# A change to a kernel

A Trainium2 kernel in raw Bass. Each change is traced through the code before it is run; then its result is given, and at the end why.

## The inputs

From the reference program:

~~~python
kernel_name = 'mk_adaln_ffn_d2_seqx_r8_19e266'
~~~

The reference program's inputs, by name, type and shape:

~~~text
x: float32 [16, 128, 128]
fside_BxSxS_0: float32 [16, 128, 128]
itok_B_18_1004: int32 [16]
itok_B_0_2: int32 [16]
L0_cond_Wq: float32 [128, 128]
L0_cond_bq: float32 [128]
L0_cond_Wk: float32 [128, 128]
L0_cond_bk: float32 [128]
L0_cond_Wv: float32 [128, 128]
L0_cond_bv: float32 [128]
L0_cond_Wo: float32 [128, 128]
L0_cond_bo: float32 [128]
L0_cond_b_prev: float32 [1, 1, 128]
L0_cond_b_self: float32 [1, 1, 128]
L0_ffn_gate_w: float32 [128, 24]
L0_ffn_gate_b: float32 [24]
L0_ffn_w1: float32 [24, 128, 512]
L0_ffn_b1: float32 [24, 512]
L0_ffn_w2: float32 [24, 512, 128]
L0_ffn_b2: float32 [24, 128]
L1_cond_W1: float32 [128, 32]
L1_cond_b1: float32 [32]
L1_cond_v: float32 [32]
L1_ffn_gate_w: float32 [8, 128]
L1_ffn_w_gate: float32 [8, 128, 176]
L1_ffn_w_up: float32 [8, 128, 176]
L1_ffn_w_down: float32 [8, 176, 128]
L1_ffn_sw_gate: float32 [128, 352]
L1_ffn_sw_up: float32 [128, 352]
L1_ffn_sw_down: float32 [352, 128]
~~~

## The kernel

This version passes the check below. Parts that the changes do not touch are left out, as marked.

~~~python
from contextlib import ExitStack
import concourse.bass as bass
from concourse import mybir
ALU = mybir.AluOpType
ACT = mybir.ActivationFunctionType
AX_X = mybir.AxisListType.X
F32 = mybir.dt.float32
BF16 = mybir.dt.bfloat16
I32 = mybir.dt.int32
U32 = mybir.dt.uint32
P = 128
B = 16
H = 16
DH = P // H
NG, NJ = 4, 4
SCALE = float(DH) ** -0.5
# ... lines 17 to 30 stand in the diff
NSH = [(0, 128), (128, 128), (256, 96)]
NS1 = len(NSH)
# ... lines 33 to 48 stand in the diff
            return ctx.enter_context(nc.sbuf_tensor(name, shape, dt))
        def bank(name):
            return ctx.enter_context(nc.psum_tensor(name, [P, 512], F32))
        def sem(name):
            return ctx.enter_context(nc.semaphore(name))
        banks = [bank(f"bank{i}") for i in range(8)]
        ident = sb("ident", [P, P])
        identb = sb("identb", [P, P], BF16)
        before = sb("before", [P, P], BF16)
# ... lines 58 to 63 left out
        region_of = sb("region_of", [P, E0])
# ... lines 65 to 70 left out
        is_pre = sb("is_pre", [P, B])
        is_post = sb("is_post", [P, B])
        is_cloze = sb("is_cloze", [P, B])
# ... lines 74 to 76 left out
        prebias = sb("prebias", [P, P])
        postbias = sb("postbias", [P, P])
        clozebias = sb("clozebias", [P, P])
        poolbias = sb("poolbias", [P, B, P])
# ... lines 81 to 87 stand in the diff
        boB = sb("boB", [P, P])
        gate0 = sb("gate0", [P, E0])
# ... lines 90 to 102 left out
        xin = [sb(f"xin{i}", [P, P]) for i in range(2)]
        fin = [sb(f"fin{i}", [P, P]) for i in range(2)]
# ... lines 105 to 111 stand in the diff
        v32 = [t[:, NJ:2 * NJ, :].rearrange("p j (a c) -> p (j a) c", c=32) for t in qexp]
        oT = qexp[0][:, 2 * NJ:3 * NJ, :].rearrange("p g q -> p (g q)")
        kexp = [t[:, 3 * NJ:4 * NJ, :] for t in qexp]
# ... lines 115 to 124 left out
        pT = [sb(f"pT{i}", [P, NJ * P]) for i in range(2)]
        den, rec = sb("den", [P, H]), sb("rec", [P, H])
        t1, t2 = sb("t1", [P, P]), sb("t2", [P, P])
# ... lines 128 to 134 stand in the diff
        topf = sb("topf", [P, 2])
        picked = [sb(f"picked{i}", [P, E0], BF16) for i in range(2)]
        onehot = sb("onehot", [P, B, 2, E0])
# ... lines 138 to 141 left out
        slotf = sb("slotf", [P, B, 2])
        slots = [sb(f"slots{i}", [P, 2], U32) for i in range(2)]
        gelu_warm = sb("gelu_warm", [P, 1])
        g1, g2, eg = sb("g1", [P, B]), sb("g2", [P, B]), sb("eg", [P, B])
        ntf = sb("ntf", [P, E0])
        nti = sb("nti", [P, E0], I32)
        incl, excl = sb("incl", [P, E0]), sb("excl", [P, E0])
        below, under = sb("below", [P, E0]), sb("under", [P, E0])
        ej, tj = sb("ej", [P, 1]), sb("tj", [P, 1])
        table = sb("table", [P, 2])
        table_i = sb("table_i", [1, P], I32)
# ... lines 153 to 179 stand in the diff
        x2 = part(0, 4).rearrange("p (b d) -> p b d", b=B)
        x2T = part(4)
# ... lines 182 to 184 left out
        sc_, rs_ = sb("sc_", [P, BLK]), sb("rs_", [P, BLK])
# ... lines 186 to 193 stand in the diff
        top1 = sb("top1", [P, BLK, 8])
        topi1 = sb("topi1", [P, BLK, 8], U32)
# ... lines 196 to 229 left out
        pool_const = sem("pool_const")
# ... lines 231 to 266 left out
        attT_ready = sem("attT_ready")
# ... lines 268 to 286 stand in the diff
        chain_m = sem("chain_m")
# ... lines 288 to 290 left out
        chain_c = sem("chain_c")
        carried = sem("carried")
        chain_x = sem("chain_x")
        table_ready = sem("table_ready")
# ... lines 295 to 301 stand in the diff
        xT_in_ps = sem("xT_in_ps")
        xT_ready = sem("xT_ready")
        hid_in_ps = sem("hid_in_ps")
        gelu_done = sem("gelu_done")
        y_in_ps = sem("y_in_ps")
        y_ready = sem("y_ready")
        y_out = [sem(f"y_out{r}") for r in ring]
        gathered = [sem(f"gathered{i}") for i in range(2)]
        xr_in = [sem(f"xr_in{i}") for i in range(2)]
        x2_ready = sem("x2_ready")
# ... lines 312 to 322 left out
        filled = sem("filled")
# ... lines 324 to 337 left out
        yy_in = [sem(f"yy_in{k}") for k in range(NB)]
# ... lines 339 to 342 left out
        psY, psZ, psX, psO = banks[4:8]
        ps_ks, ps_k = psY[:, 0:P], psY[:, P:2 * P]
        OW = H * (DH + 1)
        ps_o, ps_self = psY[:, 0:OW], psY[:, OW:OW + H]
        ps_rank, ps_tot = (psY[:, OW + H + E0 * k:OW + H + E0 * (k + 1)] for k in range(2))
# ... lines 348 to 359 stand in the diff
        def pipeline(eng, step):
            for i in range(LEAD):
                step(i, i % 2, i // 2)
            with eng.Fori(LEAD // 2, B // 2) as n:
                for p in range(2):
                    step(2 * n + p, p, n)
            for i in range(B, STEPS):
                step(i, i % 2, i // 2)
        def known(i):
            return type(i) is int
        def active(i, lag):
            return not known(i) or 0 <= i - lag < B
        def upto(v):
            return min(v, B) if known(v) else v
        def atleast(eng, s, v):
            if not known(v) or v > 0:
                eng.wait_ge(s, v)
        def carry(eng):
            eng.sem_inc(carried, 1)
        block = ctx.enter_context(nc.Block())
        @block.sync
        def _(sp):
            def load(i, p, n):
                if known(i) and i >= B:
                    return
                if not known(i) or i >= 2:
                    sp.wait_ge(x_in_ps, i - 1)
                sp.dma_start(xin[p][:, :], a["x"][bass.ds(i, 1)].rearrange("o t d -> (o t) d")).then_inc(s_in[p], 16)
                sp.dma_start(fin[p][:, :], a["fside_BxSxS_0"][bass.ds(i, 1)].rearrange("o t d -> (o t) d")).then_inc(s_in[p], 16)
# ... lines 389 to 395 left out
            sp.dma_start(lens_i[:, :], a["itok_B_18_1004"].unsqueeze(0).broadcast_to([P, B])).then_inc(w_att, 16)
            sp.dma_start(wv[:, :], a["L0_cond_Wv"]).then_inc(w_att, 16)
            load(1, 1, 0)
            sp.dma_start(types_i[:, :], a["itok_B_0_2"].unsqueeze(0).broadcast_to([P, B])).then_inc(w_rest, 16)
            sp.dma_start(wo[:, :], a["L0_cond_Wo"]).then_inc(w_rest, 16)
            sp.dma_start(cols[:, 6:7], a["L0_cond_bv"].unsqueeze(1)).then_inc(w_rest, 16)
            sp.dma_start(cols[:, 4:5], a["L0_cond_bo"].unsqueeze(1)).then_inc(w_rest, 16)
            sp.dma_start(cols[0:A1, 5:6], a["L1_cond_b1"].unsqueeze(1)).then_inc(w_rest, 16)
# ... lines 404 to 413 stand in the diff
            sp.dma_start(vcol[:, :], a["L1_cond_v"].unsqueeze(1)).then_inc(w_l1, 16)
# ... lines 415 to 419 left out
            sp.dma_start(wsg[:, :], a["L1_ffn_sw_gate"]).then_inc(w_l1, 16)
# ... lines 421 to 430 stand in the diff
                                 a["L0_ffn_w2"][bass.ds(e + k, 1)].rearrange("o p f -> (o p) f")).then_inc(w2_in, 16)
# ... lines 432 to 468 stand in the diff
            xs1_j = xs1_dram.rearrange("(m p) d -> m p d", p=P)
            for j in range(TILES1):
# ... lines 471 to 474 left out
                sp.dma_start(xt1[r][:, :], xs1_j[bass.ds(m, 1)].rearrange("o p d -> (o p) d")).then_inc(xt1_in[r], 16)
# ... lines 476 to 486 left out
        def _(pool):
            g = nc.gpsimd
            def select(t, op, pattern, base, mult, fill):
                return g.affine_select(out=t, in_=t, compare_op=op, fill=fill, base=base, pattern=pattern,
                                       channel_multiplier=mult)
            steps = [0]
            def done(ins):
                steps[0] += 1
                ins.then_inc(pool_const, 1)
                pool.wait_ge(pool_const, steps[0])
            done(g.memset(ident[:, :], 0.0))
            done(select(ident[:, :], ALU.not_equal, [[-1, P]], 0, 1, 1.0))
            done(g.memset(ind[:, :], SCALE))
            done(select(ind[:, :], ALU.is_ge, [[-DH, H]], 0, 1, 0.0))
# ... lines 501 to 507 stand in the diff
            done(g.memset(before[:, :], 1.0))
            done(select(before[:, :], ALU.is_gt, [[1, P]], 0, -1, 0.0))
            done(g.iota(iota_e[:, :], pattern=[[1, E0]], base=0, channel_multiplier=0, allow_small_or_imprecise_dtypes=True))
# ... lines 511 to 537 stand in the diff
                if known(i) and i == 1:
                    pool.wait_ge(rows_masked, 1)
                    pool.wait_ge(chain_c, 7)
                atleast(pool, a_in_ps, 4 * (i - 2))
                pool.wait_ge(kA_ready, i)
                g.tensor_tensor(kexp[1 - p], kA[:, :].unsqueeze(1).broadcast_to([P, NG, P]),
                                rowmask[:, :].unsqueeze(2).broadcast_to([P, NG, P]), ALU.mult).then_inc(kexp_ready, 1)
# ... lines 545 to 603 stand in the diff
                for t in range(BLK):
                    b = BLK * k + t
# ... lines 606 to 616 stand in the diff
                pool.wait_ge(yb1_ready, j + 1)
                pool.wait_ge(xt1_in[r], 16 * (j // RING1 + 1))
                g.indirect_dma_start(ys1_dram, bass.IndirectOffsetOnAxis(ap=xt1[r][:, P:P + 1].bitcast(U32), axis=0),
                                     yb1[r][:, :], None, bounds_check=YS1 - 1, oob_is_err=False).then_inc(y1_sent[r], 16)
        @block.tensor
        def _(pe):
            pe.wait_ge(w_att, 16 * 8)
            pe.wait_ge(pool_const, FIRST_CONSTS)
# ... lines 625 to 660 left out
            def step(i, p, n):
# ... lines 662 to 718 left out
                if active(i, 0):
# ... lines 720 to 722 left out
                    pe.transpose(ps_xf[:, P:2 * P], fin[p][:, :], ident[:, :]).then_inc(x_in_ps, 1)
                if active(i, 4):
                    pe.wait_ge(mid_read, i)
                    pe.wait_ge(aT_ready, i - 3)
                    pe.matmul(ps_a, attT[p][:, :], wo[:, :], start=True, stop=True)
                    pe.matmul(ps_lg, aT[p][:, :], gate0[:, :], start=True, stop=True).then_inc(y_in_ps, 1)
            pipeline(pe, step)
# ... lines 730 to 739 stand in the diff
            pe.wait_ge(plan_ready, 1)
# ... lines 741 to 747 stand in the diff
                for c in range(C0):
                    if not first or r > 0:
                        pe.wait_ge(gelu_done, C0 * (j - 1) + (c + 1))
                    pe.matmul(banks[c][:, 0:P], w1[r][:, c * P:(c + 1) * P], xT[r % 2][:, :], start=True, stop=True).then_inc(hid_in_ps, 1)
            def down(j, r):
                e = pe.value_load(table_i[0:1, bass.ds(j, 1)], min_val=0, max_val=E0 - 1)
                for c in range(C0):
                    pe.wait_ge(gelu_done, C0 * j + (c + 1))
# ... lines 756 to 905 left out
        def _(act):
# ... lines 907 to 928 left out
            def step(i, p, n):
# ... lines 930 to 967 left out
                if active(i, 1):
                    if known(i) and i == 1:
                        act.wait_ge(v_zeroed, 2)
                        act.wait_ge(chain_c, 5)
# ... lines 972 to 978 left out
            act.wait_ge(gap_exp, 1)
# ... lines 980 to 990 stand in the diff
                    for c in range(C0):
                        act.wait_ge(hid_in_ps, C0 * j + (c + 1))
                        if c == 0:
                            if not first or r >= 2:
# ... lines 995 to 1006 stand in the diff
                    act.wait_ge(f_pe, FRONT_PE * k + 1)
# ... lines 1008 to 1057 left out
        def _(dve):
# ... lines 1059 to 1064 left out
                def add(self, ins):
                    self.k += 1
                    assert self.k <= self.per
                    ins.then_inc(self.s, 1)
                def link(self, ins):
                    self.add(ins)
                    dve.wait_ge(self.s, self.base + self.k)
# ... lines 1072 to 1111 left out
            def below_maximum(i, p, g):
# ... lines 1113 to 1124 left out
                    v.tensor_tensor(*least).then_inc(top_ready, 1)
                else:
# ... lines 1127 to 1133 stand in the diff
                sl = slotf[:, bass.ds(b, 1), :].rearrange("p o k -> p (o k)")
                cr.start(b)
                cr.k = 2
                cr.join()
                cr.link(v.tensor_tensor(rank[:, :], rank[:, :], region_of[:, :], ALU.add))
# ... lines 1139 to 1145 stand in the diff
                if not active(i, 5):
# ... lines 1147 to 1158 left out
                v.tensor_tensor(picked[1 - p][:, :], onehot[:, bass.ds(b, 1), 0, :].rearrange("p o e -> p (o e)"),
                                onehot[:, bass.ds(b, 1), 1, :].rearrange("p o e -> p (o e)"), ALU.add).then_inc(picks_ready, 1)
            def step(i, p, n):
                hd = lambda t: t[:, :].rearrange("p (h d) -> p h d", h=H)
                if known(i) and i == 1:
                    types_constants()
                    dve.wait_ge(pool_const, CONSTS)
                if active(i, 5):
# ... lines 1167 to 1175 stand in the diff
                    dve.wait_ge(v_ready, i - 2)
                    v.tensor_tensor(hd(t1), hd(vs[1 - p]), ws[1 - p][:, :].unsqueeze(2).broadcast_to([P, H, DH]), ALU.mult).then_inc(t1_ready, 1)
                pick_stages(i, p)
                if active(i, 1):
# ... lines 1180 to 1183 left out
                    v.scalar_tensor_tensor(out=kA[:, :], in0=ps_k, scalar=ps_k[:, 0:1],
                                           in1=valid[:, bass.ds(i - 1, 1), :].rearrange("p o k -> p (o k)"),
                                           op0=ALU.subtract, op1=ALU.mult).then_inc(kA_ready, 1)
# ... lines 1187 to 1214 left out
                if active(i, 2):
# ... lines 1216 to 1218 left out
                    v.tensor_tensor(sm[:, :], mm[:, :], nself[p][:, :], ALU.subtract).then_inc(shift_ready, 1)
            pipeline(dve, step)
            ct = Chain(chain_t, 40)
# ... lines 1222 to 1225 left out
            ct.link(v.tensor_scalar(nti[:, :], held[:, :], float(P - 1), None, ALU.add))
# ... lines 1227 to 1233 stand in the diff
            ct.link(v.tensor_reduce(tj[:, :], under[:, :], AX_X, ALU.max))
# ... lines 1235 to 1260 stand in the diff
            v.engine_nop().then_inc(gT_ready, 1)
            nl = dve.value_load(rounds[0:1, 0:1], min_val=MIN_TILES // RING - 1, max_val=MAX_TILES // RING - 1)
            def take_xT(j, r, first):
                dve.wait_ge(xT_in_ps, j + 1)
                if not first or j >= 2:
                    dve.wait_ge(hid_in_ps, C0 * (j - 1))
                v.tensor_copy(xT[r % 2][:, :], banks[4 + r % 2][:, 0:P]).then_inc(xT_ready, 1)
            def take_y(j, r, n):
# ... lines 1269 to 1274 stand in the diff
                first = known(n) and n == 0
                for r in ring:
                    j = RING * n + r
# ... lines 1278 to 1287 left out
            pc, pd, pr = (banks[6], banks[4]), (banks[7], banks[5]), (banks[0], banks[1])
            cx = Chain(chain_x, 1000)
            dve.wait_ge(pool_const, ALL_CONSTS)
# ... lines 1291 to 1314 stand in the diff
                v.tensor_tensor(x2[:, blk, :], mix2[:, :, :], a_all[:, blk, :], ALU.add).then_inc(x2_ready, 1)
            def cond(k, stage):
                bp, ba = BACK_PE * k, BACK_ACT * k
                c, d = pc[k % 2], pd[k % 2]
                blk = slice(BLK * k, BLK * (k + 1))
                if stage == 1:
                    dve.wait_ge(f_pe, FRONT_PE * k + 3)
                    cx.link(v.tensor_tensor(ms[:, :, :], c[:, :].rearrange("p (b l) -> p b l", b=BLK), poolbias[:, blk, :], ALU.add))
                    v.tensor_reduce(nm[:, :], ms[:, :, :], AX_X, ALU.max, negate=True).then_inc(f_dve, 1)
# ... lines 1324 to 1374 left out
            def shared_sum(k):
                blk = slice(BLK * k, BLK * (k + 1))
# ... lines 1377 to 1440 left out
            for k in range(NB):
                blk = slice(BLK * k, BLK * (k + 1))
# ... lines 1443 to 1452 left out
def kernel(**inputs):
# ... lines 1454 to 1458 left out
    arrays, aps = {}, {}
# ... lines 1460 to 1463 left out
    for name in _INS:
        v = _np.ascontiguousarray(laid[name])
# ... lines 1466 to 1476 stand in the diff
~~~

## The check

Each version is built for the chip and then run in the instruction-level simulator with its race detector on. The run must end, and the outputs must be finite and agree with the reference within bounds. A version can fail by a data race, a semaphore race, a deadlock, NaN or inf, wrong values, a read of memory that it has not written, or a refusal by the build. The simulator fills memory that was never written with NaN and refuses most reads of bytes that still belong to an earlier tile.

## Change 1, to the kernel above

~~~diff
--- before.py
+++ after.py
@@ -17,14 +17,15 @@
 BIG = 1.0e30
 E0, F0 = 24, 512
 C0 = F0 // P
-RUNS = B + 1
+RUNS = B
 REGION = RUNS * P
 RING = 4
 PAD_TILES = RING - 1
-ZERO_TILES = 12
 MIN_TILES = B * P * 2 // P
 MAX_TILES = B * P * 2 // P + E0 + PAD_TILES + 1
-YROWS = MAX_TILES * P
+XS0_TILES = E0 * RUNS
+FR8 = 8
+SLAB = 32
 E1, F1 = 8, 176
 FS = 2 * F1
 FR = F1 - P
@@ -33,16 +34,15 @@
 RW = P + 2
 TILES1 = B * P * 2 // P + E1
 RING1 = 10
-FILL_TILES = 14
-FILLS = 10
-XS_TILES = FILLS * FILL_TILES
+XS_TILES = E1 * RUNS
+FILLS = XS_TILES // FR8
 YS1 = B * P * 2
 A1 = 32
 ROUTE_SCALE = 2.5
 BLK = 4
 NB = B // BLK
 W = BLK * P
-def attention_moe_kernel(nc, a, out, at_dram, ids_dram, ys_dram, xs1_dram, ys1_dram):
+def attention_moe_kernel(nc, a, out, xs0_dram, ys_dram, xs1_dram, ys1_dram):
     ctx = ExitStack()
     with ctx:
         def sb(name, shape, dt=F32):
@@ -81,7 +81,6 @@
         aux = sb("aux", [P, (B + E0) * P])
         term = aux[:, 0:B * P].rearrange("p (b l) -> p b l", b=B)
         b2_all = aux[:, B * P:(B + E0) * P].rearrange("p (e d) -> p e d", e=E0)
-        zrow = sb("zrow", [P, P])
         ones_e = sb("ones_e", [P, E0])
         wq, wk, wv, wo = (sb(n, [P, P]) for n in ("wq", "wk", "wv", "wo"))
         cols = sb("cols", [P, 7])
@@ -105,7 +104,7 @@
         xfT = [sb(f"xfT{i}", [P, 2 * P]) for i in range(2)]
         kA = sb("kA", [P, P])
         qb, prod = (sb(n, [P, P]) for n in ("qb", "prod"))
-        valid = poolbias
+        valid = sb("valid", [P, B, P])
         cself, cdiff = sb("cself", [P, 1]), sb("cdiff", [P, 1])
         qexp = [sb(f"qexp{i}", [P, H, P]) for i in range(2)]
         ones_h = sb("ones_h", [P, H, 1])
@@ -128,7 +127,8 @@
         att = [sb(f"att{i}", [P, P]) for i in range(2)]
         attT = [sb(f"attT{i}", [P, P]) for i in range(2)]
         aT = [sb(f"aT{i}", [P, P]) for i in range(2)]
-        a_all = sb("a_all", [P, B, P])
+        rows = [sb(f"rows{k}", [P, B, RW]) for k in range(2)]
+        a_all = rows[0][:, :, 0:P]
         lg = sb("lg", [P, E0])
         top8 = sb("top8", [P, 8])
         topi = sb("topi", [P, 8], U32)
@@ -153,27 +153,18 @@
         rounds_f = sb("rounds_f", [P, 1])
         rounds_i = sb("rounds_i", [P, 1], I32)
         rounds = sb("rounds", [P, 1], I32)
-        tile_list = sb("tile_list", [P, 1], U32)
-        tile_ids = sb("tile_ids", [P, P])
-        tile_rows = sb("tile_rows", [P, P], U32)
-        tok = [sb(f"tok{i}", [P, 1]) for i in range(2)]
-        row_r = [sb(f"row_r{r}", [P, 1], U32) for r in range(RING)]
-        ybase = sb("ybase", [P, E0])
-        ysel = sb("ysel", [P, B, 2, E0])
-        yoff = sb("yoff", [P, B, 2])
-        yslotf = sb("yslotf", [P, B, 2])
-        yslot = sb("yslot", [P, B * 2], U32)
+        place_i = sb("place_i", [1, P], I32)
+        idr = [sb(f"idr{r}", [P, 1], U32) for r in range(RING)]
         ring = range(RING)
-        xt = [sb(f"xt{r}", [P, P]) for r in ring]
+        xt = [sb(f"xt{r}", [P, RW]) for r in ring]
         w1 = [sb(f"w1_{r}", [P, F0 + C0]) for r in ring]
         w2_all = sb("w2_all", [P, E0, C0 * P])
         xT = [sb(f"xT{i}", [P, P]) for i in range(2)]
         hT = [sb(f"hT{i}", [P, C0, P]) for i in range(2)]
         yb = [sb(f"yb{r}", [P, P]) for r in ring]
-        y1 = [qexp[0][:, BLK * i:BLK * (i + 1), :] for i in range(2)]
-        y2 = [qexp[0][:, BLK * (2 + i):BLK * (3 + i), :] for i in range(2)]
+        yv = [qexp[0][:, 2 * BLK * i:2 * BLK * (i + 1), :].rearrange("p (b k) d -> p b k d", k=2) for i in range(2)]
         mix1, mix2, ms, pe_ = (qexp[1][:, BLK * i:BLK * (i + 1), :] for i in range(4))
-        xr = [sb(f"xr{i}", [P, BLK, P]) for i in range(2)]
+        xr = [t[:, :].rearrange("p (b d) -> p b d", b=BLK) for t in pT]
         yy = [qexp[i // 2][:, 2 * BLK * (i % 2):2 * BLK * (i % 2 + 1), :].rearrange("p (b k) d -> p b k d", k=2) for i in range(NB)]
         late = w2_all[:, :, :].rearrange("p e f -> p (e f)")
         part = lambda n, m=1: late[:, W * n:W * (n + m)]
@@ -186,8 +177,7 @@
         pn = part(5).rearrange("p (b d) -> p b d", b=BLK)
         pnT = part(6)
         plT = [part(7 + i) for i in range(2)]
-        rows = [sb(f"rows{k}", [P, B, RW]) for k in range(2)]
-        fill = sb("fill", [P, RW])
+        fill = sb("fill", [P, FR8, RW])
         l8 = sb("l8", [P, BLK, E1])
         ls10, e10 = (sb(n, [P, BLK, E1 + 2]) for n in ("ls10", "e10"))
         z8 = sb("z8", [P, BLK])
@@ -268,19 +258,12 @@
         aT_in_ps = sem("aT_in_ps")
         aT_ready = sem("aT_ready")
         a_ready = sem("a_ready")
-        a_stored = sem("a_stored")
-        tok_next = sem("tok_next")
-        listed = sem("listed")
         logits_in_ps = sem("logits_in_ps")
         picks_ready = sem("picks_ready")
         rank_in_ps = sem("rank_in_ps")
         slots_ready = sem("slots_ready")
-        scattered = sem("scattered")
-        zeroed = sem("zeroed")
-        rows_in = sem("rows_in")
-        rows_in_ps = sem("rows_in_ps")
-        rows_ready = sem("rows_ready")
-        copied = sem("copied")
+        scattered = [sem(f"scattered{i}") for i in range(2)]
+        filled0 = [sem(f"filled0_{t}") for t in range(RUNS)]
         xt_in = [sem(f"xt_in{r}") for r in range(RING)]
         chain_q = sem("chain_q")
         chain_n = sem("chain_n")
@@ -295,7 +278,6 @@
         table_in_ps = sem("table_in_ps")
         plan_ready = sem("plan_ready")
         gap_exp = sem("gap_exp")
-        yslot_ready = sem("yslot_ready")
         biases_in = sem("biases_in")
         w2_in = sem("w2_in")
         tile_in = [sem(f"tile_in{r}") for r in ring]
@@ -348,12 +330,13 @@
         ps_a, ps_lg = psY[:, 208:208 + P], psY[:, 336:336 + E0]
         ps_v, ps_vs, ps_q = (psZ[:, i * P:(i + 1) * P] for i in range(3))
         ps_xf, ps_att, ps_aT = psX[:, 0:256], psX[:, 256:384], psX[:, 384:512]
-        FIRST_CONSTS = 8
-        CONSTS = 18
-        ALL_CONSTS = CONSTS + 20
+        FIRST_CONSTS = 7
+        CONSTS = 15
+        FILL_CONSTS = CONSTS + 6
+        PIECES = 5 * NB
+        ALL_CONSTS = FILL_CONSTS + 16 + PIECES
         CHAIN_TYPES = 13
         STEPS = B + 6
-        STORES = B + 6
         FRONT_PE, FRONT_ACT, BACK_PE, BACK_ACT, BACK_DVE = 3, 3, 5, 4, 5
         LEAD = 8
         LOADS = 6
@@ -404,10 +387,6 @@
             for dst, ap, n in ((boB, a["L0_cond_bo"], P), (gate0bB, a["L0_ffn_gate_b"], E0)):
                 sp.dma_start(dst[:, :], ap.unsqueeze(0).broadcast_to([P, n])).then_inc(w_rest, 16)
             sp.dma_start(gate0[:, :], a["L0_ffn_gate_w"]).then_inc(w_rest, 16)
-            sp.wait_ge(pool_const, FIRST_CONSTS)
-            for part in range(RUNS * E0 // (P // 2)):
-                sp.dma_start(ids_dram[(P // 2) * part:(P // 2) * (part + 1), :], zrow[0:P // 2, :]).then_inc(listed, 16)
-            sp.dma_start(ids_dram[(P // 2) * (part + 1):, :], zrow[0:RUNS * E0 % (P // 2), :]).then_inc(listed, 16)
             for i in range(2, LOADS):
                 load(i, i % 2, i // 2)
             sp.dma_start(w1c[:, :], a["L1_cond_W1"]).then_inc(w_l1, 16)
@@ -421,10 +400,13 @@
             sp.dma_start(wsu[:, :], a["L1_ffn_sw_up"]).then_inc(w_l1, 16)
             for c, (f, m) in enumerate(NSH):
                 sp.dma_start(wsd[0:m, c, :], a["L1_ffn_sw_down"][f:f + m, :]).then_inc(w_l1, 16)
-            def store(i):
-                sp.wait_ge(a_ready, i - 5)
-                sp.dma_start(at_dram[bass.ds(i - 6, 1)].rearrange("o t d -> (o t) d"),
-                             a_all[:, bass.ds(i - 6, 1), :].rearrange("p o d -> p (o d)")).then_inc(a_stored, 16)
+            xs0_t = xs0_dram.rearrange("(e t c r) d -> t c e (r d)", t=RUNS, c=SLAB, r=P // SLAB)
+            fills = fill[0:SLAB, 0:P // SLAB, :].rearrange("c r d -> c (r d)").unsqueeze(1).broadcast_to([SLAB, E0, P // SLAB * RW])
+            def fill0(t):
+                sp.dma_start(xs0_t[bass.ds(t, 1)].rearrange("o c e f -> (o c) e f"), fills).then_inc(filled0[t], 16)
+            xs1_t = xs1_dram.rearrange("(g p r) d -> g p (r d)", p=P, r=FR8)
+            def fill1(g):
+                sp.dma_start(xs1_t[bass.ds(g, 1)].rearrange("o p f -> (o p) f"), fill[:, :, :].rearrange("p r d -> p (r d)")).then_inc(filled, 16)
             def keep_w2(e):
                 for k in range(2):
                     sp.dma_start(w2_all[:, bass.ds(e + k, 1), :].rearrange("p o f -> p (o f)"),
@@ -432,37 +414,57 @@
             for i in range(4, LOADS):
                 keep_w2(2 * (i - 4))
             sp.dma_start(b2_all, a["L0_ffn_b2"].unsqueeze(0).broadcast_to([P, E0, P])).then_inc(biases_in, 16)
-            sp.wait_ge(pool_const, ALL_CONSTS)
-            xs1_t = xs1_dram.rearrange("(g m p) d -> g p m d", p=P, m=FILL_TILES)
-            with sp.Fori(LOADS // 2, B // 2) as n:
-                for p in range(2):
-                    load(2 * n + p, p, n)
-                    store(2 * n + p)
-                    keep_w2(4 * n + (2 * p - 8))
-                    sp.dma_start(xs1_t[bass.ds(2 * n + (p - LOADS), 1)].rearrange("o p m d -> (o p) m d"),
-                                 fill[:, :].unsqueeze(1).broadcast_to([P, FILL_TILES, RW])).then_inc(filled, 16)
-            ys_t = ys_dram.rearrange("(j p) d -> p j d", p=P)
-            for i in range(B, STORES):
-                store(i)
-                for j in range((i - B) * ZERO_TILES, MAX_TILES, 3 * ZERO_TILES) if i < B + 3 else ():
-                    sp.dma_start(ys_t[:, j:j + ZERO_TILES, :], zrow[:, :].unsqueeze(1).broadcast_to([P, ZERO_TILES, P])).then_inc(zeroed, 16)
+            sp.wait_ge(pool_const, FILL_CONSTS)
+            for t in range(3):
+                fill0(t)
+            for i in range(LOADS, B):
+                load(i, i % 2, i // 2)
+                keep_w2(2 * (i - 4))
+                fill0(i - 3)
+                fill1(i - LOADS)
+            for t in range(B - 3, B):
+                fill0(t)
+            for g in range(B - LOADS, FILLS):
+                fill1(g)
             sp.wait_ge(plan_ready, 1)
             nl = sp.value_load(rounds[0:1, 0:1], min_val=MIN_TILES // RING - 1, max_val=MAX_TILES // RING - 1)
             w1_d = a["L0_ffn_w1"]
-            def load_tile(j, r, wait):
-                if wait is not None:
-                    sp.wait_ge(gelu_done, C0 * wait)
-                e = sp.value_load(table_i[0:1, bass.ds(j, 1)], min_val=0, max_val=E0 - 1)
-                sp.dma_start(w1[r][:, :], w1_d[bass.ds(e, 1)].rearrange("o d f -> (o d) f")).then_inc(tile_in[r], 16)
+            xs0_j = xs0_dram.rearrange("(m p) d -> m p d", p=P)
+            def tile_place(j):
+                return sp.value_load(place_i[0:1, bass.ds(j, 1)], min_val=0, max_val=XS0_TILES - 1)
+            def load_weights(m, r):
+                sp.dma_start(w1[r][:, :], w1_d[bass.ds(m // RUNS, 1)].rearrange("o d f -> (o d) f")).then_inc(tile_in[r], 16)
+            def load_rows(m, r):
+                sp.dma_start(xt[r][:, :], xs0_j[bass.ds(m, 1)].rearrange("o p d -> (o p) d")).then_inc(xt_in[r], 16)
+            places = [tile_place(r) for r in ring]
             for r in ring:
-                load_tile(r, r, None)
+                load_weights(places[r], r)
+            for p in range(2):
+                sp.wait_ge(scattered[p], 32 * (B // 2))
+            for r in ring:
+                load_rows(places[r], r)
             with sp.Fori(1, nl + 1) as n:
                 for r in ring:
-                    load_tile(RING * n + r, r, RING * n + (r - RING + 1))
+                    m = tile_place(RING * n + r)
+                    sp.wait_ge(gelu_done, C0 * (RING * n + (r - RING + 1)))
+                    load_weights(m, r)
+                    sp.wait_ge(y_ready, RING * n + (r - RING + 1))
+                    load_rows(m, r)
+            m = tile_place(RING * nl + RING)
+            sp.wait_ge(y_ready, RING * nl + 1)
+            load_rows(m, 0)
+            ys_b = ys_dram.rearrange("(b t k) d -> t b k d", t=P, k=2)
+            def load_block(k):
+                blk = slice(BLK * k, BLK * (k + 1))
+                sp.dma_start(xr[k % 2][:, :, :], a["x"][blk].rearrange("b t d -> t b d")).then_inc(xr_in[k % 2], 16)
+                if k == 0:
+                    for r in ring:
+                        sp.wait_ge(y_out[r], nl * 16 + 16)
+                sp.dma_start(yv[k % 2], ys_b[:, blk, :, :]).then_inc(gathered[k % 2], 16)
             for k in range(NB):
                 if k >= 2:
                     sp.wait_ge(x2_ready, k - 1)
-                sp.dma_start(xr[k % 2][:, :, :], a["x"][BLK * k:BLK * (k + 1)].rearrange("b t d -> t b d")).then_inc(xr_in[k % 2], 16)
+                load_block(k)
             sp.wait_ge(plan1_ready, 1)
             sp.wait_ge(filled, 16 * FILLS)
             sp.wait_ge(rows_sent, 16 * 2 * B)
@@ -501,7 +503,6 @@
             done(select(ind[:, :], ALU.is_ge, [[DH, H]], DH - 1, -1, 0.0))
             done(g.iota(iota_p[:, :], pattern=[[0, 1]], base=0, channel_multiplier=1, allow_small_or_imprecise_dtypes=True))
             done(g.iota(iota_k[:, :], pattern=[[1, P]], base=0, channel_multiplier=0, allow_small_or_imprecise_dtypes=True))
-            done(g.memset(zrow[:, :], 0.0))
             assert steps[0] == FIRST_CONSTS
             done(g.tensor_copy(identb[:, :], ident[:, :]))
             done(g.memset(onesb[:, :], 1.0))
@@ -511,27 +512,39 @@
             done(g.iota(region_of[:, :], pattern=[[REGION, E0]], base=0, channel_multiplier=0, allow_small_or_imprecise_dtypes=True))
             done(g.memset(held[:, :], 0.0))
             done(g.memset(ones_e[:, :], 1.0))
-            for i in range(2):
-                done(g.iota(tok[i][:, :], pattern=[[0, 1]], base=i * P, channel_multiplier=1, allow_small_or_imprecise_dtypes=True))
             assert steps[0] == CONSTS
-            def second_layer_constants(i):
+            across = lambda t: t[:, :].unsqueeze(1).broadcast_to([P, BLK, P])
+            along = lambda t, blk: t[:, blk].unsqueeze(2).broadcast_to([P, BLK, P])
+            def later_constants(i):
                 if i == 0:
+                    done(g.memset(fill[:, :, :], 0.0))
+                    done(g.iota(fill[:, :, P:P + 1].bitcast(U32), pattern=[[0, FR8], [0, 1]], base=YS1, channel_multiplier=1))
+                    for k in range(2):
+                        done(g.memset(rows[k][:, :, P + 1:P + 2], 0.0))
+                        done(g.iota(rows[k][:, :, P:P + 1].bitcast(U32), pattern=[[2 * P, B], [0, 1]], base=k, channel_multiplier=2))
+                    assert steps[0] == FILL_CONSTS
+                if i == 1:
                     done(g.memset(prebias[:, :], 0.0))
                     done(select(prebias[:, :], ALU.is_ge, [[-1, P]], 0, 1, -BIG))
                     done(g.memset(postbias[:, :], 0.0))
                     done(select(postbias[:, :], ALU.is_ge, [[1, P]], 0, -1, -BIG))
                     done(g.memset(clozebias[:, :], 0.0))
                     done(select(clozebias[:, :], ALU.not_equal, [[-1, P]], 0, 1, -BIG))
-                if i == 1:
-                    for k in range(2):
-                        done(g.iota(rows[k][:, :, P:P + 1].bitcast(U32), pattern=[[2 * P, B], [0, 1]], base=k, channel_multiplier=2))
-                    done(g.memset(fill[:, :], 0.0))
-                    done(g.iota(fill[:, P:P + 1].bitcast(U32), pattern=[[0, 1]], base=YS1, channel_multiplier=1))
+                if i == 2:
                     for t in range(8):
                         done(g.memset(pow8[0:1, t:t + 1], float(8 ** t)))
                     done(g.iota(region1[:, :], pattern=[[REGION, E1]], base=0, channel_multiplier=0, allow_small_or_imprecise_dtypes=True))
                     done(g.iota(held1[:, :], pattern=[[REGION, E1]], base=0, channel_multiplier=0, allow_small_or_imprecise_dtypes=True))
-                    assert steps[0] == ALL_CONSTS
+                if 3 <= i < 3 + NB:
+                    if i == 3:
+                        pool.wait_ge(chain_c, CHAIN_TYPES)
+                    blk = slice(BLK * (i - 3), BLK * (i - 2))
+                    done(g.tensor_tensor(poolbias[:, blk, :], across(prebias), along(is_pre, blk), ALU.mult))
+                    for mask, kind in ((postbias, is_post), (clozebias, is_cloze)):
+                        done(g.tensor_tensor(term[:, blk, :], across(mask), along(kind, blk), ALU.mult))
+                        done(g.tensor_tensor(poolbias[:, blk, :], poolbias[:, blk, :], term[:, blk, :], ALU.add))
+                    if i == 2 + NB:
+                        assert steps[0] == ALL_CONSTS
             def expand(i, p):
                 if not active(i, 1):
                     return
@@ -545,59 +558,30 @@
                 pool.wait_ge(qb_ready, i)
                 g.tensor_tensor(qexp[1 - p][:, 0:NJ, :], qb[:, :].unsqueeze(1).broadcast_to([P, NJ, P]),
                                 headmask[:, :].unsqueeze(2).broadcast_to([P, NJ, P]), ALU.mult).then_inc(qexp_pool, 1)
-            def dispatch(i, p, n):
+            def dispatch(i, p):
                 if active(i, 6):
                     pool.wait_ge(slots_ready, i - 5)
-                    if known(i) and i == 6:
-                        pool.wait_ge(listed, 16 * (RUNS * E0 // (P // 2) + 1))
+                    pool.wait_ge(filled0[i - 6], 16)
                     carry(pool)
                     for k in range(2):
-                        g.indirect_dma_start(ids_dram.rearrange("r (t o) -> (r t) o", o=1), bass.IndirectOffsetOnAxis(ap=slots[p][:, k:k + 1], axis=0),
-                                             tok[p][:, :], None).then_inc(scattered, 16)
+                        g.indirect_dma_start(xs0_dram, bass.IndirectOffsetOnAxis(ap=slots[p][:, k:k + 1], axis=0),
+                                             rows[k][:, i - 6, :], None).then_inc(scattered[p], 16)
                 expand(i, p)
-                if known(i):
-                    second_layer_constants(i)
-                if active(i, 6):
-                    pool.wait_ge(scattered, 32 * (i - 5))
-                    carry(pool)
-                    g.tensor_scalar(tok[p][:, :], tok[p][:, :], float(2 * P), None, ALU.add).then_inc(tok_next, 1)
-                    pool.wait_ge(tok_next, i - 5)
-            pipeline(pool, dispatch)
+                later_constants(i)
+            for i in range(STEPS):
+                dispatch(i, i % 2)
+            def send_result(j, r):
+                pool.wait_ge(y_ready, j + 1)
+                carry(pool)
+                g.indirect_dma_start(ys_dram, bass.IndirectOffsetOnAxis(ap=idr[r][:, 0:1], axis=0),
+                                     yb[r][:, :], None, bounds_check=YS1 - 1, oob_is_err=False).then_inc(y_out[r], 16)
             pool.wait_ge(plan_ready, 1)
-            pool.wait_ge(scattered, 32 * B)
-            g.indirect_dma_start(tile_ids[:, :], None, ids_dram,
-                                 bass.IndirectOffsetOnAxis(ap=tile_list[:, 0:1], axis=0)).then_inc(rows_in, 16)
-            def gather_tile(j, r, wait):
-                if wait is not None:
-                    pool.wait_ge(xT_in_ps, wait)
-                g.tensor_copy(row_r[r][:, :], tile_rows[:, bass.ds(j, 1)]).then_inc(copied, 1)
-                pool.wait_ge(copied, j + 1)
-                carry(pool)
-                g.indirect_dma_start(xt[r][:, :], None, at_dram.rearrange("b t d -> (b t) d"),
-                                     bass.IndirectOffsetOnAxis(ap=row_r[r][:, 0:1], axis=0)).then_inc(xt_in[r], 16)
-            pool.wait_ge(rows_ready, 1)
-            pool.wait_ge(a_stored, 16 * B)
+            nl = pool.value_load(rounds[0:1, 0:1], min_val=MIN_TILES // RING - 1, max_val=MAX_TILES // RING - 1)
             for r in ring:
-                gather_tile(r, r, None)
-            nl = pool.value_load(rounds[0:1, 0:1], min_val=MIN_TILES // RING - 1, max_val=MAX_TILES // RING - 1)
+                send_result(r, r)
             with pool.Fori(1, nl + 1) as n:
                 for r in ring:
-                    gather_tile(RING * n + r, r, RING * n + (r - RING + 1))
-            gather_tile(RING * nl + RING, 0, RING * nl + 1)
-            for r in ring:
-                pool.wait_ge(y_out[r], 16)
-            pool.wait_ge(yslot_ready, 1)
-            for r in ring:
-                pool.wait_ge(y_out[r], nl * 16 + 16)
-            carry(pool)
-            def collect(k):
-                if k >= 2:
-                    pool.wait_ge(x2_ready, k - 1)
-                for t in range(BLK):
-                    for s, y in ((0, y1), (1, y2)):
-                        n = 2 * (BLK * k + t) + s
-                        g.indirect_dma_start(y[k % 2][:, t, :], None, ys_dram,
-                                             bass.IndirectOffsetOnAxis(ap=yslot[:, n:n + 1], axis=0)).then_inc(gathered[k % 2], 16)
+                    send_result(RING * n + r, r)
             def send_rows(k):
                 pool.wait_ge(b_act, BACK_ACT * k + 3)
                 pool.wait_ge(b_dve, BACK_DVE * k + 5)
@@ -606,11 +590,7 @@
                     for s in range(2):
                         g.indirect_dma_start(xs1_dram, bass.IndirectOffsetOnAxis(ap=places1[:, b, s:s + 1], axis=0),
                                              rows[s][:, b, :], None).then_inc(rows_sent, 16)
-            collect(0)
-            collect(1)
             for k in range(NB):
-                if k + 2 < NB:
-                    collect(k + 2)
                 send_rows(k)
             for j in range(TILES1):
                 r = j % RING1
@@ -730,10 +710,10 @@
             pe.wait_ge(table_ready, 1)
             pe.wait_ge(mid_read, B + 4)
             pe.wait_ge(a_ready, B)
-            pe.transpose(psY[0:1, 0:P], table[:, 0:1], ident[:, :]).then_inc(table_in_ps, 1)
+            for k in range(2):
+                m = pe.transpose(psY[0:1, k * P:(k + 1) * P], table[:, k:k + 1], ident[:, :])
+            m.then_inc(table_in_ps, 1)
             pe.wait_ge(aT_ready, B)
-            pe.wait_ge(rows_in, 16)
-            pe.transpose(psX[:, 0:P], tile_ids[:, :], ident[:, :]).then_inc(rows_in_ps, 1)
             pe.wait_ge(v_ready, B)
             pe.wait_ge(w_l1, 16 * 12)
             pe.transpose(psZ[:, 0:E1], gate1[:, :], ident[0:E1, 0:E1]).then_inc(gT_in_ps, 1)
@@ -741,7 +721,7 @@
             nl = pe.value_load(rounds[0:1, 0:1], min_val=MIN_TILES // RING - 1, max_val=MAX_TILES // RING - 1)
             def transpose_tile(j, r, n):
                 pe.wait_ge(xt_in[r], 16 * (n + 1))
-                pe.transpose(banks[4 + r % 2][:, 0:P], xt[r][:, :], ident[:, :]).then_inc(xT_in_ps, 1)
+                pe.transpose(banks[4 + r % 2][:, 0:P], xt[r][:, 0:P], ident[:, :]).then_inc(xT_in_ps, 1)
             def up(j, r, n, first):
                 pe.wait_ge(tile_in[r], 16 * (n + 1))
                 pe.wait_ge(xT_ready, j + 1)
@@ -980,11 +960,6 @@
             s.activation(gelu_warm[:, :], eg[:, 0:1], ACT.Gelu)
             act.wait_ge(plan_ready, 1)
             nl = act.value_load(rounds[0:1, 0:1], min_val=MIN_TILES // RING - 1, max_val=MAX_TILES // RING - 1)
-            ys_t = ys_dram.rearrange("(j p) d -> j p d", p=P)
-            act.wait_ge(zeroed, 16 * (MAX_TILES // ZERO_TILES))
-            def send(j, r):
-                act.wait_ge(y_ready, j + 1)
-                act.dma_start(ys_t[bass.ds(j, 1)].rearrange("o p d -> (o p) d"), yb[r][:, :]).then_inc(y_out[r], 16)
             def round_of_tiles(n, first):
                 for r in ring:
                     j = RING * n + r
@@ -995,12 +970,9 @@
                                 act.wait_ge(t_in_ps, RING * n + (r - 1))
                         s.activation(hT[r % 2][:, c, :], banks[c][:, 0:P], ACT.Gelu,
                                      bias=w1[r][:, F0 + c:F0 + c + 1]).then_inc(gelu_done, 1)
-                    if r > 0 or not first:
-                        send(j - 1, (r - 1) % RING)
             round_of_tiles(0, True)
             with act.Fori(1, nl + 1) as n:
                 round_of_tiles(n, False)
-            send(nl * RING + (RING - 1), RING - 1)
             pc, pd, pr = (banks[6], banks[4]), (banks[7], banks[5]), (banks[0], banks[1])
             def front(k, stage):
                 if stage == 0:
@@ -1127,7 +1099,7 @@
                     cm.link(v.tensor_tensor(*least))
                     atleast(dve, pT_in_ps, 4 * b + (g - 1))
                     v.tensor_tensor(ps[0][:, :, :], view, ofg(ntop).unsqueeze(2).broadcast_to([P, NG, P]), ALU.add).then_inc(sub_done, 1)
-            def slot_stages(i, p):
+            def slot_stages(i, p, n):
                 if not active(i, 6):
                     return
                 b = i - 6
@@ -1139,7 +1111,7 @@
                 cr.link(v.tensor_tensor(rsel[:, :, :], onehot[:, bass.ds(b, 1), :, :].rearrange("p o k e -> p (o k) e"),
                                         rank[:, :].unsqueeze(1).broadcast_to([P, 2, E0]), ALU.mult))
                 cr.link(v.tensor_reduce(sl, rsel[:, :, :], AX_X, ALU.add))
-                atleast(dve, scattered, 32 * (i - 7))
+                atleast(dve, scattered[p], 32 * (n - 3))
                 carry(dve)
                 v.tensor_copy(slots[p][:, :], sl).then_inc(slots_ready, 1)
             def pick_stages(i, p):
@@ -1167,9 +1139,11 @@
                     cl.start(i - 5)
                     dve.wait_ge(y_in_ps, i - 4)
                     cl.add(v.tensor_tensor(lg[:, :], ps_lg, gate0bB[:, :], ALU.add))
-                    v.tensor_tensor(a_all[:, bass.ds(i - 5, 1), :].rearrange("p o d -> p (o d)"), ps_a, boB[:, :], ALU.add).then_inc(a_ready, 1)
+                    for k in range(2):
+                        m = v.tensor_tensor(rows[k][:, bass.ds(i - 5, 1), 0:P].rearrange("p o d -> p (o d)"), ps_a, boB[:, :], ALU.add)
+                    m.then_inc(a_ready, 1)
                 below_maximum(i, p, 0)
-                slot_stages(i, p)
+                slot_stages(i, p, n)
                 below_maximum(i, p, 1)
                 if active(i, 3):
                     dve.wait_ge(ws_ready, i - 2)
@@ -1227,7 +1201,6 @@
             ct.link(v.tensor_scalar(nti[:, :], nti[:, :], 7, None, ALU.arith_shift_right))
             ct.link(v.tensor_copy(ntf[:, :], nti[:, :]))
             ct.link(v.tensor_tensor_scan(incl[:, :], ones_e[:, :], ntf[:, :], 0.0, ALU.mult, ALU.add))
-            ct.add(v.tensor_tensor(excl[:, :], incl[:, :], ntf[:, :], ALU.subtract))
             ct.link(v.tensor_scalar(below[:, :], incl[:, :], iota_p[:, 0:1], None, ALU.is_le))
             ct.add(v.tensor_reduce(ej[:, :], below[:, :], AX_X, ALU.add))
             ct.link(v.tensor_tensor(under[:, :], below[:, :], incl[:, :], ALU.mult))
@@ -1235,26 +1208,18 @@
             ct.link(v.tensor_tensor(tj[:, :], iota_p[:, :], tj[:, :], ALU.subtract))
             ct.link(v.scalar_tensor_tensor(out=tj[:, :], in0=ej[:, :], scalar=float(RUNS), in1=tj[:, :], op0=ALU.mult, op1=ALU.add))
             ct.add(v.tensor_scalar(table[:, 0:1], ej[:, :], float(E0 - 1), None, ALU.min))
-            ct.add(v.tensor_scalar(tile_list[:, :], tj[:, :], float(E0 * RUNS - 1), None, ALU.min))
+            ct.add(v.tensor_scalar(table[:, 1:2], tj[:, :], float(XS0_TILES - 1), None, ALU.min))
             ct.link(v.tensor_scalar(rounds_i[:, :], incl[:, E0 - 1:E0], -1.0, None, ALU.add))
             v.engine_nop().then_inc(table_ready, 1)
             ct.add(v.tensor_scalar(rounds[:, :], rounds_i[:, :], 2, None, ALU.arith_shift_right))
             dve.wait_ge(table_in_ps, 1)
+            ct.add(v.tensor_copy(place_i[:, :], psY[0:1, P:2 * P]))
             ct.link(v.tensor_copy(table_i[:, :], psY[0:1, 0:P]))
             v.engine_nop().then_inc(plan_ready, 1)
             dve.wait_ge(gap_exp, 1)
             ct.link(v.tensor_scalar(g1[:, :], eg[:, :], 1.0, None, ALU.add))
             ct.link(v.reciprocal(g1[:, :], g1[:, :]))
             ct.link(v.tensor_tensor(g2[:, :], g1[:, :], eg[:, :], ALU.mult))
-            ct.link(v.scalar_tensor_tensor(out=ybase[:, :], in0=excl[:, :], scalar=float(P), in1=region_of[:, :], op0=ALU.mult, op1=ALU.subtract))
-            ct.link(v.tensor_tensor(ysel[:, :, :, :].rearrange("p b k e -> p (b k) e"), onehot[:, :, :, :].rearrange("p b k e -> p (b k) e"),
-                                    ybase[:, :].unsqueeze(1).broadcast_to([P, 2 * B, E0]), ALU.mult))
-            ct.link(v.tensor_reduce(yoff[:, :, :].rearrange("p b k -> p (b k)"), ysel[:, :, :, :].rearrange("p b k e -> p (b k) e"), AX_X, ALU.add))
-            ct.link(v.tensor_tensor(yslotf[:, :, :], slotf[:, :, :], yoff[:, :, :], ALU.add))
-            ct.link(v.tensor_copy(yslot[:, :], yslotf[:, :, :].rearrange("p b k -> p (b k)")))
-            v.engine_nop().then_inc(yslot_ready, 1)
-            dve.wait_ge(rows_in_ps, 1)
-            v.tensor_copy(tile_rows[:, :], psX[:, 0:P]).then_inc(rows_ready, 1)
             dve.wait_ge(gT_in_ps, 1)
             ct.add(v.tensor_copy(gate1T[:, :], psZ[:, 0:E1]))
             ct.link(v.tensor_scalar(vB[:, :], onesb[0:A1, :], vcol[:, 0:1], None, ALU.mult))
@@ -1269,6 +1234,7 @@
                 e = dve.value_load(table_i[0:1, bass.ds(j, 1)], min_val=0, max_val=E0 - 1)
                 dve.wait_ge(t_in_ps, j + 1)
                 atleast(dve, y_out[r], 16 * n)
+                v.tensor_copy(idr[r][:, :], xt[r][:, P:P + 1].bitcast(U32))
                 v.tensor_tensor(yb[r][:, :], banks[6 + r % 2][:, 0:P], b2_all[:, bass.ds(e, 1), :].rearrange("p o d -> p (o d)"),
                                 ALU.add).then_inc(y_ready, 1)
             def round_of_tiles(n):
@@ -1291,24 +1257,18 @@
             for t in ht1:
                 v.memset(t[:, F1:2 * P], 0.0).then_inc(ht1_zero, 1)
             dve.wait_ge(ht1_zero, 2)
-            across = lambda t: t[:, :].unsqueeze(1).broadcast_to([P, B, P])
-            along = lambda t: t[:, :].unsqueeze(2).broadcast_to([P, B, P])
-            cx.link(v.tensor_tensor(poolbias[:, :, :], across(prebias), along(is_pre), ALU.mult))
-            for mask, kind in ((postbias, is_post), (clozebias, is_cloze)):
-                cx.link(v.tensor_tensor(term, across(mask), along(kind), ALU.mult))
-                cx.link(v.tensor_tensor(poolbias[:, :, :], poolbias[:, :, :], term, ALU.add))
             def mixing(k):
                 blk = slice(BLK * k, BLK * (k + 1))
-                dve.wait_ge(gathered[k % 2], 16 * 2 * BLK * (k // 2 + 1))
+                dve.wait_ge(gathered[k % 2], 16 * (k // 2 + 1))
                 dve.wait_ge(xr_in[k % 2], 16 * (k // 2 + 1))
                 for t in range(BLK):
                     b = BLK * k + t
-                    cx.add(v.scalar_tensor_tensor(out=mix1[:, t, :], in0=y1[k % 2][:, t, :], scalar=g1[:, b:b + 1], in1=xr[k % 2][:, t, :],
+                    cx.add(v.scalar_tensor_tensor(out=mix1[:, t, :], in0=yv[k % 2][:, t, 0, :], scalar=g1[:, b:b + 1], in1=xr[k % 2][:, t, :],
                                                   op0=ALU.mult, op1=ALU.add))
                 cx.join()
                 for t in range(BLK):
                     b = BLK * k + t
-                    cx.add(v.scalar_tensor_tensor(out=mix2[:, t, :], in0=y2[k % 2][:, t, :], scalar=g2[:, b:b + 1], in1=mix1[:, t, :],
+                    cx.add(v.scalar_tensor_tensor(out=mix2[:, t, :], in0=yv[k % 2][:, t, 1, :], scalar=g2[:, b:b + 1], in1=mix1[:, t, :],
                                                   op0=ALU.mult, op1=ALU.add))
                 cx.join()
                 dve.wait_ge(a_ready, B)
@@ -1466,11 +1426,10 @@
         arrays[f"in_{name}_dram"] = v
         aps[name] = nc.dram_tensor(f"in_{name}_dram", v.shape, _mybir.dt.from_np(v.dtype), kind="ExternalInput").ap()
     out = nc.dram_tensor("out_0_dram", (B, P, P), F32, kind="ExternalOutput").ap()
-    at = nc.dram_tensor("attention_output", (B, P, P), F32, kind="Internal").ap()
-    ids = nc.dram_tensor("expert_tokens", (E0 * RUNS, P), F32, kind="Internal").ap()
-    ys = nc.dram_tensor("expert_outputs", (YROWS, P), F32, kind="Internal").ap()
+    xs0 = nc.dram_tensor("layer0_rows", (XS0_TILES * P, RW), F32, kind="Internal").ap()
+    ys = nc.dram_tensor("expert_outputs", (YS1, P), F32, kind="Internal").ap()
     xs1 = nc.dram_tensor("layer1_rows", (XS_TILES * P, RW), F32, kind="Internal").ap()
     ys1 = nc.dram_tensor("layer1_outputs", (YS1, P), F32, kind="Internal").ap()
-    attention_moe_kernel(nc, aps, out, at, ids, ys, xs1, ys1)
+    attention_moe_kernel(nc, aps, out, xs0, ys, xs1, ys1)
     r = _run(nc, [arrays], core_ids=[0])
     return r.results[0]["out_0_dram"]
~~~

### Trace

1. Hunks in order.
- Constants: RUNS 17 to 16, REGION 2048, XS0_TILES 384, FR8, SLAB, XS_TILES 140 to 128, FILLS 10 to 16.
- Buffers: zrow, the tile lists, ysel and yslot go. `valid` gets its own bytes, `a_all` becomes a view of `rows[0]`, xt widens to 130 columns, xr aliases pT, and yv replaces y1/y2. fill grows; place_i and idr are new.
- Semaphores: nine go, `scattered` becomes two, `filled0` is 16.
- SP: fill0, fill1, unrolled loads, tile loads by place, block reload.
- Pool: constants moved, poolbias computed here, row scatter, send_result.
- PE: two table transposes, and the row-id transpose goes. ACT: sends go.
- DVE: rows written twice, plan, idr, mixing waits. DRAM: xs0, and ys of YS1 rows.

2. Counts of pool_const. FIRST loses zrow: 8 to 7. CONSTS loses zrow and two tok iotas: 18 to 15. `later_constants(0)` has memset, iota and 2x2, which is 6. i=1 has 6 and i=2 has 8+2, together 16. i=3..6 have 5 each, 20 = PIECES. Every assert holds, the last at i=6.

3. Does the Pool block on `pool.wait_ge(chain_c, CHAIN_TYPES)` at i=3? DVE runs `types_constants()` in its step 1, fed by w_rest loads that SP issues before load(2). The prebias, postbias and clozebias it multiplies were finished at i=1 through `done`. poolbias no longer shares bytes with `valid`, so attention's reads of `valid` are safe. DVE still waits ALL_CONSTS before using poolbias.

4. Fill geometry. `"(e t c r) d -> t c e (r d)"` with t=16, c=32, r=4 needs 24·16·128 = 49152 rows, which is XS0_TILES·P. The destination is [32, 24, 520] and the source is fill[0:32, 0:4] broadcast to [32, 24, 520]. fill1: 128 tiles·128 = 16·128·8 rows; g runs 0..9 in the loop and 10..15 after it, so `filled` reaches 16·16. fill0 gets t=0..2, then i-3 = 3..12, then 13..15, each once. keep_w2 starts at 0 and 2, then 4..22, which covers all 24.

5. Can a scatter land on a tile whose fill is still in flight? Batch b gives an expert at most 128 rows, so after batch b every rank is below 128(b+1), in tiles 0..b. Pool waits `filled0[i - 6]` for b=0,1,..., so by batch b all of 0..b have landed, and later fills touch other tiles. The highest slot is 23·2048+2047 = 49151, in bounds. The byte ranges are disjoint although fills stride across the tensor; a detector that widened strided ranges to their span would complain, and nothing printed says it does.

6. Could SP and the Pool starve each other? fill0(t) follows load(t+3), which waits x_in_ps at t+2, while Pool needs it at its step t+6. The first three fills need only Pool's i=0 constants. No cycle appears.

7. Slot reuse. DVE waits `scattered[p]` at 32·(n-3). For i=8, p=0, n=4 it wants 32, the two DMAs of batch 0. For i=16, n=8, it wants 160, five batches (0, 2, 4, 6, 8). Here b=10 and slots[0] was last used by batch 8, so the count is exact. The next pair on that semaphore needs slots_ready, which follows this wait, so each wait is for a full total. SP waits 32·8 = 256 on each, which matches sixteen batches.

8. rows as scatter source. DVE writes both rows[k][:, b, 0:P] at i=5+b, with a_ready on the second write, and slots_ready comes later on the same FIFO. Columns P and P+1 were set at Pool i=0, so no NaN travels. Layer 1 overwrites rows after x2 for that block: mixing reads a_all, then increments x2_ready, and layer 1's values descend from x2. The lines that write rows in layer 1 are left out.

9. The plan. Column 1 of table is min(ej·16 + j - start, 383), and place//16 gives the expert. Padding has ej=24, so at least 384, clipped to tile 383 and expert 23, agreeing with table column 0 clipped at 23. That tile holds fill ids unless expert 23 owns more than 1920 rows. Even a duplicate would carry equal values. The two transposes write psY[0:1, 0:256]. This now crosses ps_rank and ps_a, but table_ready comes after DVE's whole pipeline, and a_ready B and mid_read are waited. The Trainium skill's PSUM page says a transpose's first_mm clears bits, not data, so the first result survives. place_i is copied before the link on table_i, hence before plan_ready.

10. Did the removed psX transpose and rows_ready carry another order? DVE read psZ for gate1T after rows_ready in the old code too, so the order between that read and the write of banks[5] never came from there; it comes from `pe.wait_ge(xT_ready, j + 1)` in `up`, if the left-out calls put `up(0)` before the transpose of tile 1 and DVE's `take_xT(0)` after the gate1T copy.

11. Tile rings. Round n, r: weights wait gelu_done 4(j-3), so tile j-4 is done. Rows wait y_ready j-3, so idr and the transpose of tile j-4 have read xt[r]. n=1, r=0: j=4, waits 4 and 1. The final extra load is tile 4nl+4 into xt[0], waiting y_ready 4nl+1, and xt_in[0] reaches 16(nl+2). The largest index is 60, below 128.

12. idr has no increment of its own. The following tensor_tensor carries y_ready on the same engine, and the Trainium skill's PSUM page calls VectorE's queue strict FIFO. Its overwrite follows `y_out[r]` at 16n. The copy is u32 to u32 with values at most 4223, exact under the VectorE page's 2^24 limit.

13. Result rows: id 256b+2p+k matches `"(b t k) d"`. Each of the 4096 rows is written once; fill ids from 4096 exceed YS1-1 and are dropped, as layer 1 already does. No unwritten row is read. SP waits all four y_out at 16nl+16 before reading ys.

14. Reload buffers. xr over pT and yv over qexp[0] are first written after SP has seen y_ready, which follows all attention work on PE and DVE. Reuse at k=2 waits x2_ready 1. gathered is 16 per block, matching `16 * (k // 2 + 1)`. pT has 512 columns, BLK·P. yy reuses qexp later, after the mixing.

15. Space: about 17.4 KB per partition leaves (a_all, xr, ysel, lists, zrow) and about 12.4 KB arrives (valid 8192, fill 3640, place_i, xt, idr). Semaphores rise by 8; the total is in left-out lines.

16. Layer 1 with 128 tiles: the clip of padding places is in a left-out line. If it uses XS_TILES-1, it stays in bounds at 127.

17. Weighing: no fault was met. The riskiest new access is the row scatter into xs0 beside live fills, closed by `pool.wait_ge(filled0[i - 6], 16)` and the rank bound. Remaining doubt lies in the left-out layer-1 clip, the semaphore total and the detector's treatment of strided DRAM. The forecast is a pass.

Verdict before the run: it passes the check (chance of passing: 77 in 100).

### Result

The version passed the check. It also gave the right result on a Trainium2 chip.

## Why change 1 passed

A near version failed with a semaphore race:

~~~text
SemaphoreRace: Pool (I-1257) waits for semaphore $150 filled0 >= 16, which can be met by SP (I-102) (incremented it to 16) and also by SP (I-204) (incremented it to 80): on hardware the wait may pass after either.
~~~

From that version to this one (the hunks that bear on the fault; 4 others are left out):

~~~diff
--- before.py
+++ after.py
@@ -263,6 +263,6 @@
         rank_in_ps = sem("rank_in_ps")
         slots_ready = sem("slots_ready")
-        scattered = sem("scattered")
-        filled0 = sem("filled0")
+        scattered = [sem(f"scattered{i}") for i in range(2)]
+        filled0 = [sem(f"filled0_{t}") for t in range(RUNS)]
         xt_in = [sem(f"xt_in{r}") for r in range(RING)]
         chain_q = sem("chain_q")
@@ -404,5 +404,5 @@
             fills = fill[0:SLAB, 0:P // SLAB, :].rearrange("c r d -> c (r d)").unsqueeze(1).broadcast_to([SLAB, E0, P // SLAB * RW])
             def fill0(t):
-                sp.dma_start(xs0_t[bass.ds(t, 1)].rearrange("o c e f -> (o c) e f"), fills).then_inc(filled0, 16)
+                sp.dma_start(xs0_t[bass.ds(t, 1)].rearrange("o c e f -> (o c) e f"), fills).then_inc(filled0[t], 16)
             xs1_t = xs1_dram.rearrange("(g p r) d -> g p (r d)", p=P, r=FR8)
             def fill1(g):
@@ -418,10 +418,9 @@
             for t in range(3):
                 fill0(t)
-            with sp.Fori(LOADS // 2, B // 2) as n:
-                for p in range(2):
-                    load(2 * n + p, p, n)
-                    keep_w2(4 * n + (2 * p - 8))
-                    fill0(2 * n + (p - 3))
-                    fill1(2 * n + (p - LOADS))
+            for i in range(LOADS, B):
+                load(i, i % 2, i // 2)
+                keep_w2(2 * (i - 4))
+                fill0(i - 3)
+                fill1(i - LOADS)
             for t in range(B - 3, B):
                 fill0(t)
@@ -559,18 +559,19 @@
                 g.tensor_tensor(qexp[1 - p][:, 0:NJ, :], qb[:, :].unsqueeze(1).broadcast_to([P, NJ, P]),
                                 headmask[:, :].unsqueeze(2).broadcast_to([P, NJ, P]), ALU.mult).then_inc(qexp_pool, 1)
-            def dispatch(i, p, n):
+            def dispatch(i, p):
                 if active(i, 6):
                     pool.wait_ge(slots_ready, i - 5)
-                    pool.wait_ge(filled0, 16 * (i - 5))
+                    pool.wait_ge(filled0[i - 6], 16)
                     carry(pool)
                     for k in range(2):
                         g.indirect_dma_start(xs0_dram, bass.IndirectOffsetOnAxis(ap=slots[p][:, k:k + 1], axis=0),
-                                             rows[k][:, bass.ds(i - 6, 1), :].rearrange("p o d -> p (o d)"), None).then_inc(scattered, 16)
+                                             rows[k][:, i - 6, :], None).then_inc(scattered[p], 16)
                 expand(i, p)
-                if known(i):
-                    later_constants(i)
-            pipeline(pool, dispatch)
+                later_constants(i)
+            for i in range(STEPS):
+                dispatch(i, i % 2)
             def send_result(j, r):
                 pool.wait_ge(y_ready, j + 1)
+                carry(pool)
                 g.indirect_dma_start(ys_dram, bass.IndirectOffsetOnAxis(ap=idr[r][:, 0:1], axis=0),
                                      yb[r][:, :], None, bounds_check=YS1 - 1, oob_is_err=False).then_inc(y_out[r], 16)
~~~

The place most easily broken is the row scatter into `xs0_dram`, which must land after the constant fill of the same rows. The line that keeps it right is `pool.wait_ge(filled0[i - 6], 16)`, with `.then_inc(filled0[t], 16)`. Each of the sixteen semaphores receives one DMA's 16, so the wait can be met only by that fill. Batch b reaches at most tile b of an expert, and the Pool has already waited for the tiles before it.

The near version put every fill on one `filled0`. Its message says the Pool's wait for 16 could be met by I-102, which brought it to 16, or by I-204, which brought it to 80, five fills. The DMA page gives the rule: increments of DMAs in flight together mix, so a total below the full one does not name a transfer; one semaphore per in-flight slot.

Indexing by `i - 6` and `t` in Python needs known integers, which is likely why SP's loop and the Pool's pipeline were unrolled. `scattered` was split too. There DVE's `32 * (n - 3)` is the full count of its parity when tested, because the next scatter of that parity needs the later `slots_ready`. The message does not mention `scattered`.

The trace in hindsight. The forecast was right. Step 5 decided it: a separate semaphore for each fill, plus the bound of tile b for batch b; step 7 did the same for `scattered`. Step 10 holds: `gate1T` is copied from psZ, which is banks[5] (`psY, psZ, psX, psO = banks[4:8]`), and in the old DVE code that copy came after the increment of `rows_ready`, so `rows_ready` could not order it before a write of banks[5]; the wait on `xT_ready` in `up` can, and the left-out calls around it stay unseen. Step 6 is false where it says that the first three fills "need only Pool's i=0 constants": SP issues them in order after `load(5)`, which waits for `x_in_ps` at 4. The Pool first waits for a fill at its step 6, and the pass shows that no cycle follows. Steps 8, 15 and 16 leaned on left-out lines. The pass settles the strided-fill doubt, the semaphore total and the layer-1 clip for this input. Other routings were not run.

To carry over. When several DMAs on one queue are in flight and a consumer needs a particular one, check that its wait is on a semaphore only that DMA increments, or that every increment on it that the wait does not count is ordered after the wait or after the increments that the wait counts.
